# A change to a kernel

A Trainium2 kernel in Tile. Each change is traced through the code before it is run; then its result is given, and at the end why.

## The inputs

From the reference program:

~~~python
kernel_name = 'mk_conv_attn_hybrid_d2_conv_nchw128_04632b'
def setup_inputs(seed: int = 0):
    np.random.seed(seed)
    _w = jnp.asarray
    def _rec_inputs():
        import jax
        import jax.numpy as jnp
        _gk = jax.random.key(seed)
        x = -0.0005207 + 1.001 * jax.random.normal(jax.random.fold_in(_gk, 1), (4, 128, 64, 64), jnp.float32)
        return x
    x = _rec_inputs()
    def _L0_conv_setup():
        import jax, jax.numpy as jnp
        import numpy as np
        B, C, H, W = (4, 128, 64, 64)
        MEDIA_C = 64
        key = jax.random.key(seed)
        ks = jax.random.split(key, 5)
        return {'x': jax.random.normal(ks[0], (B, C, H, W), dtype=jnp.float32), 'wq': jax.random.normal(ks[1], (MEDIA_C, C), dtype=jnp.float32) * (1.0 / np.sqrt(C)), 'wk': jax.random.normal(ks[2], (MEDIA_C, C), dtype=jnp.float32) * (1.0 / np.sqrt(C)), 'wv': jax.random.normal(ks[3], (MEDIA_C, C), dtype=jnp.float32) * (1.0 / np.sqrt(C)), 'wo': jax.random.normal(ks[4], (C, MEDIA_C), dtype=jnp.float32) * (1.0 / np.sqrt(MEDIA_C))}
    _L0_conv_all = _L0_conv_setup()
    _L0_conv_in = {k: v for k, v in _L0_conv_all.items() if k in ('wq', 'wk', 'wv', 'wo', )}
    del _L0_conv_all
    def _L1_attn_setup():
        import jax, jax.numpy as jnp
        import numpy as np
        B, T, C = (4, 4096, 128)
        key = jax.random.key(seed)
        k1, k2, k3, k4 = jax.random.split(key, 4)
        x = jax.random.normal(k1, (B, T, C), dtype=jnp.float32)
        Wq = jax.random.normal(k2, (C, C), dtype=jnp.float32) * C ** (-0.5)
        Wk = jax.random.normal(k3, (C, C), dtype=jnp.float32) * C ** (-0.5)
        Wv = jax.random.normal(k4, (C, C), dtype=jnp.float32) * C ** (-0.5)
        return {'x': x, 'Wq': Wq, 'Wk': Wk, 'Wv': Wv}
    _L1_attn_all = _L1_attn_setup()
    _L1_attn_in = {k: v for k, v in _L1_attn_all.items() if k in ('Wq', 'Wk', 'Wv', )}
    del _L1_attn_all
    def _L1_ffn_setup():
        import jax, jax.numpy as jnp
        import numpy as np
        BN_EPS = 1e-05
        key = jax.random.key(seed)
        k1, k2, k3 = jax.random.split(key, 3)
        B, T, I, H = (64, 2048, 128, 128)
        x = jax.random.normal(k1, (B, T, I), dtype=jnp.float32)
        W = jax.random.normal(k2, (H, I), dtype=jnp.float32) * (1.0 / np.sqrt(I))
        V = jnp.linalg.qr(jax.random.normal(k3, (H, H), dtype=jnp.float32))[0]
        gamma = jnp.ones((H,), dtype=jnp.float32)
        beta = jnp.zeros((H,), dtype=jnp.float32)
        return {'x': x, 'W': W, 'V': V, 'gamma': gamma, 'beta': beta}
    _L1_ffn_all = _L1_ffn_setup()
    _L1_ffn_in = {k: v for k, v in _L1_ffn_all.items() if k in ('W', 'V', 'gamma', 'beta', )}
    del _L1_ffn_all
    return {
        "x": x,
        "L0_conv_wq": _L0_conv_in["wq"],
        "L0_conv_wk": _L0_conv_in["wk"],
        "L0_conv_wv": _L0_conv_in["wv"],
        "L0_conv_wo": _L0_conv_in["wo"],
        "L1_attn_Wq": _L1_attn_in["Wq"],
        "L1_attn_Wk": _L1_attn_in["Wk"],
        "L1_attn_Wv": _L1_attn_in["Wv"],
        "L1_ffn_W": _L1_ffn_in["W"],
        "L1_ffn_V": _L1_ffn_in["V"],
        "L1_ffn_gamma": _L1_ffn_in["gamma"],
        "L1_ffn_beta": _L1_ffn_in["beta"],
    }
~~~

## The kernel

This version passes the check below. Parts that the changes do not touch are left out, as marked.

~~~python
from contextlib import ExitStack
import concourse.bass as bass
import concourse.tile as tile
from concourse import mybir
from concourse.bass import ds, ts
from concourse.masks import make_causal_mask, make_identity
from concourse._compat import with_exitstack
F32 = mybir.dt.float32
AF = mybir.ActivationFunctionType
ALU = mybir.AluOpType
AX = mybir.AxisListType
PSUM = bass.MemoryType.PSUM
P = 128
BLK = 512
CHUNK = 1024
LN_EPS = 1e-5
BN_EPS = 1e-5
@with_exitstack
def general_path(
    ctx: ExitStack,
    tc: tile.TileContext,
    x: bass.AP,
# ... lines 23 to 34 left out
):
    nc = tc.nc
    B, C, N = x.shape
    M = c_wqT.shape[1]
    assert C == P and M == P // 2 and N % CHUNK == 0
    NT = N // P
    NB = N // BLK
    TPB = BLK // P
    const = ctx.enter_context(tc.tile_pool(name="const", bufs=1))
    xpool = ctx.enter_context(tc.tile_pool(name="x", bufs=1))
    xs = xpool.tile([P, B, N], F32, name="xs")
    def load(name, shape, *parts):
        t = const.tile(shape, F32, name=name)
        for dst, src in parts:
            nc.scalar.dma_start(out=dst(t), in_=src)
        return t
# ... lines 51 to 62 left out
    vf = load("vf", [P, P], (whole, f_vT))
    gamma = load("gamma", [P, 1], (whole, f_gamma))
    beta = load("beta", [P, 1], (whole, f_beta))
    ident = const.tile([P, P], F32, name="ident")
    make_identity(nc, ident)
    cmask = const.tile([P, P], F32, name="cmask")
    make_causal_mask(nc, cmask, mask_val=-1e30)
    avg = const.tile([P, P], F32, name="avg")
    nc.gpsimd.memset(avg, 1.0 / C)
    center = const.tile([P, P], F32, name="center")
    nc.vector.tensor_scalar(center, ident, 1.0 / C, None, ALU.subtract)
    def layernorm(b, ps_c, wk, use):
        live = {}
        for s in range(NB + 2):
            if s < NB:
                ps = ps_c.tile([P, 2, BLK], F32, tag="s", name="ln_ps")
                nc.tensor.matmul(ps[:, 0, :], lhsT=center, rhs=xs[:, b, ts(s, BLK)], start=True, stop=True)
                sq = wk.tile([P, BLK], F32, tag="ln_sq", name="ln_sq")
                nc.scalar.activation(sq, ps[:, 0, :], AF.Square)
                live[s] = (ps, sq)
            if 0 <= s - 1 < NB:
                ps, sq = live.pop(s - 1)
                nc.tensor.matmul(ps[:, 1, :], lhsT=avg, rhs=sq, start=True, stop=True)
                var = wk.tile([P, BLK], F32, tag="ln_var", name="ln_var")
                nc.vector.tensor_scalar(var, ps[:, 1, :], LN_EPS, None, ALU.add)
                nc.vector.reciprocal(var, var)
                nc.scalar.activation(var, var, AF.Sqrt)
# ... lines 90 to 94 left out
    with tc.tile_pool(name="qkv", bufs=2) as qkv, tc.tile_pool(name="work", bufs=2) as wk, tc.tile_pool(
        name="prob", bufs=3
    ) as prob, tc.tile_pool(name="probT", bufs=4) as probT, tc.tile_pool(
        name="stat", bufs=8
    ) as stat, tc.tile_pool(name="ps_s", bufs=2, space=PSUM) as ps_s, tc.tile_pool(
        name="ps_t", bufs=2, space=PSUM
    ) as ps_t, tc.tile_pool(name="ps_v", bufs=2, space=PSUM) as ps_v:
        def attention(rows, cols, v, dv, causal, finish):
            halves = dv == M
            items = []
            for i in range(NT):
                keys = (i + 1) * P if causal else N
                nch = -(-keys // CHUNK)
                items += [(i, c, min(CHUNK, keys - c * CHUNK), c == nch - 1) for c in range(nch)]
# ... lines 109 to 112 left out
            for s in range(len(items) + 6):
                if s < len(items):
                    i, c, w, last = items[s]
                    ps = ps_s.tile([P, 2, BLK], F32, tag="s", name="sc")
                    for h in range(-(-w // BLK)):
                        wh = min(BLK, w - h * BLK)
                        part = slice(h * M, h * M + M) if halves else slice(0, P)
                        diag = causal and last and (h + 1) * BLK >= w
                        nc.tensor.matmul(
                            ps[:, h, :wh],
# ... lines 123 to 127 left out
                        if diag:
                            nc.tensor.matmul(ps[:, h, wh - P : wh], lhsT=ident, rhs=cmask, start=False, stop=True)
                    sc = ps.rearrange("p a b -> p (a b)")[:, :w]
                    new = stat.tile([P, 1], F32, tag="neg", name="neg")
                    corr = None
                    if c == 0:
                        nc.vector.tensor_reduce(new, sc, AX.X, ALU.max, negate=True)
                    else:
                        mx = stat.tile([P, 1], F32, tag="mx", name="mx")
                        nc.vector.tensor_reduce(mx, sc, AX.X, ALU.max, negate=True)
                        nc.vector.tensor_tensor(new, mx, neg, ALU.min)
                        corr = stat.tile([P, 1], F32, tag="corr", name="corr")
                        nc.scalar.activation(corr, neg, AF.Exp, bias=new, scale=-1.0)
                    neg = new
                    p = prob.tile([P, CHUNK], F32, tag="p", name="p")
                    nc.scalar.activation(p[:, :w], sc, AF.Exp, bias=new)
                    state[s] = (p, corr)
                if 0 <= s - 2 < len(items):
                    i, c, w, last = items[s - 2]
                    p, corr = state[s - 2]
                    pts = []
                    for h in range(-(-w // BLK)):
                        n = min(TPB, w // P - h * TPB)
                        pt_ps = ps_t.tile([P, TPB, P], F32, tag="t", name="pt_ps")
                        for j in range(n):
                            nc.tensor.transpose(pt_ps[:, j, :], p[:, ts(h * TPB + j, P)], ident)
                        pt = probT.tile([P, TPB, P], F32, tag="pt", name="pt")
                        if h == 0:
                            nc.vector.tensor_copy(pt[:, :n, :], pt_ps[:, :n, :])
                        else:
                            nc.scalar.copy(pt[:, :n, :], pt_ps[:, :n, :])
                        pts += [pt[:, j, :] for j in range(n)]
                    state[s - 2] = (pts, corr)
                if 0 <= s - 3 < len(items):
                    i, c, w, last = items[s - 3]
                    pts, corr = state.pop(s - 3)
                    pv = ps_v.tile([P, BLK], F32, tag="v", name="pv")
# ... lines 165 to 172 left out
                    if c == 0:
                        acc = wk.tile([P, dv + 1], F32, tag="acc", name="acc")
                        nc.vector.tensor_copy(acc, pv[:, : dv + 1])
                    else:
                        nc.vector.scalar_tensor_tensor(
                            acc, in0=acc, scalar=corr, in1=pv[:, : dv + 1], op0=ALU.mult, op1=ALU.add
                        )
                    if last:
                        if i % TPB == 0:
                            grp = wk.tile([P, TPB, dv], F32, tag="grp", name="grp")
                        rec = stat.tile([P, 1], F32, tag="rec", name="rec")
# ... lines 184 to 190 left out
        def conv_layer(b):
            q = qkv.tile([P, N], F32, tag="q", name="q0")
            k = qkv.tile([P, N], F32, tag="k", name="k0")
            v = qkv.tile([P, NT, M + 1], F32, tag="v", name="v0")
            nc.gpsimd.memset(v[:, :, M : M + 1], 1.0)
            for blk in range(NB):
                xb = xs[:, b, ts(blk, BLK)]
                ps = ps_s.tile([P, 2, BLK], F32, tag="s", name="qk_ps")
# ... lines 199 to 202 left out
                vp = ps_t.tile([P, TPB, P], F32, tag="t", name="v_ps")
# ... lines 204 to 206 left out
            def finish(g, o):
                tp = ps_t.tile([P, TPB, P], F32, tag="t", name="oT_ps")
                for j in range(TPB):
                    nc.tensor.transpose(tp[:M, j, :], o[:, j, :], ident)
                oT = wk.tile([M, TPB, P], F32, tag="oT", name="oT")
                nc.scalar.copy(oT, tp[:M])
                op = ps_t.tile([P, BLK], F32, tag="t", name="o_ps")
                nc.tensor.matmul(op, lhsT=wo0, rhs=oT.rearrange("p a b -> p (a b)"), start=True, stop=True)
                xb = xs[:, b, ts(g, BLK)]
                nc.vector.tensor_tensor(xb, op, xb, ALU.add)
            attention(k, q, v, M, False, finish)
        def attn_layer(b):
            q = qkv.tile([P, N], F32, tag="q", name="q1")
            k = qkv.tile([P, N], F32, tag="k", name="k1")
            v = qkv.tile([P, NT, P + 1], F32, tag="v", name="v1")
            nc.gpsimd.memset(v[:, :, P : P + 1], 1.0)
            def project(blk, xhat):
                qp = ps_t.tile([P, BLK], F32, tag="t", name="q_ps")
                nc.tensor.matmul(qp, lhsT=wq1, rhs=xhat, start=True, stop=True)
                nc.scalar.mul(q[:, ts(blk, BLK)], qp, float(P) ** -0.5)
                kp = ps_t.tile([P, BLK], F32, tag="t", name="k_ps")
                nc.tensor.matmul(kp, lhsT=wk1, rhs=xhat, start=True, stop=True)
                nc.vector.tensor_copy(k[:, ts(blk, BLK)], kp)
                vp = ps_t.tile([P, TPB, P], F32, tag="t", name="v_ps")
                for j in range(TPB):
                    nc.tensor.matmul(vp[:, j, :], lhsT=xhat[:, ts(j, P)], rhs=wv1, start=True, stop=True)
                nc.scalar.copy(v[:, ts(blk, TPB), :P], vp)
            layernorm(b, ps_s, wk, project)
            def finish(g, o):
                tp = ps_t.tile([P, TPB, P], F32, tag="t", name="oT_ps")
                for j in range(TPB):
                    nc.tensor.transpose(tp[:, j, :], o[:, j, :], ident)
                xb = xs[:, b, ts(g, BLK)]
                nc.vector.tensor_tensor(xb, tp.rearrange("p a b -> p (a b)"), xb, ALU.add)
            attention(q, k, v, P, True, finish)
        for b in range(B):
# ... lines 243 to 245 left out
    with tc.tile_pool(name="wx", bufs=1) as wxp, tc.tile_pool(name="fwork", bufs=3) as wk:
        wx = wxp.tile([P, N, B], F32, name="wx")
        stats = wxp.tile([P, B * NB, nc.vector.BN_STATS_DIM], F32, name="stats")
        with tc.tile_pool(name="ps_ln", bufs=2, space=PSUM) as ps_ln, tc.tile_pool(
            name="ps_wx", bufs=3, space=PSUM
        ) as ps_wx:
            for b in range(B):
                def project(blk, xhat, b=b):
                    wp = ps_wx.tile([P, BLK], F32, tag="w", name="wx_ps")
                    nc.tensor.matmul(wp, lhsT=wf, rhs=xhat, start=True, stop=True)
                    nc.vector.bn_stats(stats[:, b * NB + blk, :], wp)
                    nc.scalar.copy(wx[:, ts(blk, BLK), b], wp)
                layernorm(b, ps_ln, wk, project)
        mv = wxp.tile([P, nc.vector.BN_AGGR_DIM], F32, name="mv")
        nc.vector.bn_aggr(mv, stats)
        scale = wxp.tile([P, 1], F32, name="scale")
        nc.vector.tensor_scalar(scale, mv[:, 1:2], BN_EPS, None, ALU.add)
        nc.vector.reciprocal(scale, scale)
        nc.scalar.activation(scale, scale, AF.Sqrt)
        nc.vector.tensor_tensor(scale, scale, gamma, ALU.mult)
        shift = wxp.tile([P, 1], F32, name="shift")
        nc.vector.tensor_tensor(shift, mv[:, 0:1], scale, ALU.mult)
        nc.vector.tensor_tensor(shift, beta, shift, ALU.subtract)
        STEPS = BLK // B
        with tc.tile_pool(name="ys", bufs=3) as ysp, tc.tile_pool(
            name="ps_y", bufs=2, space=PSUM
        ) as ps_y, tc.tile_pool(name="ps_o", bufs=2, space=PSUM) as ps_o:
            def preload(kb):
                wn = wk.tile([P, STEPS, B], F32, tag="wn", name="wn")
                nc.vector.tensor_scalar(wn, wx[:, ts(kb, STEPS), :], scale, shift, ALU.mult, ALU.add)
                ps = ps_y.tile([P, STEPS, B], F32, tag="y", name="y_ps")
                nc.tensor.matmul(ps, lhsT=ident, rhs=wn, start=True, stop=False, skip_group_check=True)
                return ps
            nblk = N // STEPS
            prev = None
            nxt = preload(0)
            for kb in range(nblk):
                ps = nxt
                y = ysp.tile([P, STEPS, B], F32, tag="y", name="y")
                for t in range(STEPS):
                    if prev is not None:
                        nc.tensor.matmul(
                            ps[:, t, :], lhsT=vf, rhs=prev, start=False, stop=t == STEPS - 1, skip_group_check=True
                        )
                    nc.scalar.activation(y[:, t, :], ps[:, t, :], AF.Sigmoid)
                    prev = y[:, t, :]
                    if t == STEPS // 2 and kb + 1 < nblk:
                        nxt = preload(kb + 1)
                o = ysp.tile([P, B, STEPS], F32, tag="o", name="o")
                nc.gpsimd.tensor_tensor(o, xs[:, :, ts(kb, STEPS)], y.rearrange("p t b -> p b t"), ALU.add)
                op = ps_o.tile([P, B, P], F32, tag="o", name="oT_ps")
                for b in range(B):
                    nc.tensor.transpose(op[:, b, :], o[:, b, :], ident)
                oT = ysp.tile([P, B, P], F32, tag="oT", name="oT")
                nc.vector.tensor_copy(oT, op)
                nc.sync.dma_start(out=out[:, ts(kb, STEPS), :].rearrange("b n c -> n b c"), in_=oT)
@with_exitstack
def fast_path(
# ... lines 304 to 320 left out
):
    nc = tc.nc
    B, C, N = x.shape
    M = c_wqT.shape[1]
    assert C == P and M == P // 2 and N % CHUNK == 0
    NT = N // P
    NB = N // BLK
    TPB = BLK // P
    SHIFT = 32.0
    LOW, HIGH = 1e-25, 1e25
    WARM, TOL, STEPS = 12, 1e-6, 16
    NCH = N // STEPS
    CPB = BLK // STEPS
    S = nc.vector.STREAM_SQUARE_SIZE
    Q = P // S
    const = ctx.enter_context(tc.tile_pool(name="const", bufs=1))
    xpool = ctx.enter_context(tc.tile_pool(name="x", bufs=1))
    dram = ctx.enter_context(tc.tile_pool(name="dram", bufs=1, space=bass.MemoryType.DRAM))
    dram2 = ctx.enter_context(tc.tile_pool(name="dram2", bufs=2, space=bass.MemoryType.DRAM))
    xs = xpool.tile([P, B, N], F32, name="xs")
    x2 = dram.tile([B, N, P], F32, name="x2")
    def load(engine, name, shape, *parts):
        t = const.tile(shape, F32, name=name)
        for dst, src in parts:
            engine.dma_start(out=dst(t), in_=src)
        return t
# ... lines 347 to 355 left out
    ident = const.tile([P, P], F32, name="ident")
    make_identity(nc, ident)
    ones = const.tile([P, 1], F32, name="ones")
    nc.gpsimd.memset(ones, 1.0)
    nshift = const.tile([P, 1], F32, name="nshift")
    nc.gpsimd.memset(nshift, -SHIFT)
    mhalf = const.tile([P, TPB], F32, name="mhalf")
    nc.gpsimd.memset(mhalf, -0.5)
    minus = const.tile([P, P], F32, name="minus")
    nc.vector.tensor_scalar(minus, ident, -1.0, None, ALU.mult)
    fold = const.tile([P, P], F32, name="fold")
    nc.vector.tensor_reduce(
        fold[:, :S], ident.rearrange("p (q r) -> p r q", r=S), AX.X, ALU.add
    )
    for q in range(1, Q):
        nc.vector.tensor_copy(fold[:, ts(q, S)], fold[:, :S])
    quarter = const.tile([P, TPB, Q], F32, name="quarter")
    for j in range(TPB):
        nc.vector.tensor_reduce(quarter[:, j], ident.rearrange("p (q r) -> p q r", r=S), AX.X, ALU.add)
    wf = const.tile([P, P], F32, name="wf")
    vf = const.tile([P, P], F32, name="vf")
    gamma = const.tile([P, 1], F32, name="gamma")
    beta = const.tile([P, 1], F32, name="beta")
    wo2 = load(nc.gpsimd, "wo2", [P, P], (top, c_woT), (bottom, c_woT))
    wqT = load(nc.gpsimd, "wqT", [P, P], (whole, a_wqT))
    wkT = load(nc.gpsimd, "wkT", [P, P], (whole, a_wkT))
    wv1 = load(nc.gpsimd, "wv1", [P, P], (whole, a_wv))
    good = const.tile([P, 1], F32, name="good")
    g1 = const.tile([P, P], F32, name="g1")
    recs = const.tile([P, 2, B, NT], F32, name="recs")
    stats = const.tile([P, B * NB - 1, nc.vector.BN_STATS_DIM], F32, name="stats")
    ends = const.tile([P, 9], F32, name="ends")
    nc.gpsimd.memset(ends[:, 0:1], float((B * NB - 1) * BLK))
    spare = const.tile([P, 1], F32, name="spare")
    def rsqrt(y, var, z):
        nc.gpsimd.tensor_tensor(y, var, mhalf[:, : y.shape[-1]], ALU.pow)
        nc.vector.tensor_tensor(z, y, y, ALU.mult)
        nc.vector.tensor_tensor(z, z, var, ALU.mult)
        nc.vector.tensor_scalar(z, z, -0.5, 1.5, ALU.mult, ALU.add)
        nc.vector.tensor_tensor(y, y, z, ALU.mult)
    with tc.tile_pool(name="batch", bufs=1) as batch, tc.tile_pool(name="rows", bufs=2) as rowp, tc.tile_pool(
        name="prob", bufs=4
    ) as prob, tc.tile_pool(name="work", bufs=2) as wk, tc.tile_pool(name="stat", bufs=4) as stat, tc.tile_pool(
        name="ps_s", bufs=2, space=PSUM
    ) as ps_s, tc.tile_pool(name="ps_a", bufs=1, space=PSUM) as ps_a, tc.tile_pool(
        name="ps_m", bufs=2, space=PSUM
    ) as ps_m:
        def misc(name):
            return ps_m.tile([P, BLK], F32, tag="m", name=name)
        wp = misc("warm_ps")
        for _ in range(12):
            nc.tensor.matmul(wp[:, :P], lhsT=ident, rhs=ident, start=True, stop=True)
        def form():
            gp = misc("g_ps")
            nc.tensor.matmul(gp[:, :P], lhsT=wqT, rhs=wkT, start=True, stop=True)
            nc.vector.tensor_copy(g1, gp[:, :P])
        def load_rest():
            for t, src in ((wf, f_wT), (vf, f_vT), (gamma, f_gamma), (beta, f_beta)):
                nc.gpsimd.dma_start(out=t, in_=src)
        class Batch:
            pass
# ... lines 417 to 419 left out
        def cols0(b, m):
            bt = bs[b]
            if m == 0:
                bt.kr = batch.tile([P, 2, N // 2], F32, tag="kr", name="kr")
                bt.swap = batch.tile([P, N // 2], F32, tag="swap", name="swap")
                bt.v = batch.tile([P, NT, M], F32, tag="v", name="v0")
            for h, w in enumerate((wqk, wkq)):
                ps = misc("kr_ps")
                nc.tensor.matmul(ps, lhsT=w, rhs=xs[:, b, ts(m + h * NB // 2, BLK)], start=True, stop=True)
                if h:
                    nc.scalar.copy(bt.kr[:, h, ts(m, BLK)], ps)
                else:
                    nc.vector.tensor_copy(bt.kr[:, h, ts(m, BLK)], ps)
                rows, keys = slice(M - h * M, P - h * M), slice(h * M, h * M + M)
                nc.sync.dma_start(out=bt.swap[keys, ts(m, BLK)], in_=bt.kr[rows, h, ts(m, BLK)])
        def vals0(b, m):
            ps = misc("v_ps")
            for h in range(2):
                nc.tensor.matmul(
                    ps[h * M : h * M + M], lhsT=wv0, rhs=xs[:, b, ts(m + h * NB // 2, BLK)], start=True, stop=True
                )
            vT = wk.tile([P, BLK], F32, tag="vT", name="vT")
            nc.scalar.copy(vT, ps)
            return vT
        def vals0_by_tokens(b, m, vT):
            ps = misc("vT_ps")
            for j in range(TPB):
                nc.tensor.transpose(ps[:, ts(j, P)], vT[:, ts(j, P)], ident)
            v = bs[b].v.rearrange("p (h t) c -> p t h c", h=2)[:, ts(m, TPB)]
            nc.scalar.copy(v, ps.rearrange("p (t h c) -> p t h c", h=2, c=M))
        def rows0(b, g):
            h, m = g // (NB // 2), g % (NB // 2)
            bt = bs[b]
            half = [bt.swap, bt.swap]
            half[1 - h] = bt.kr[:, h]
            bt.next.append([half[i][i * M : i * M + M, ts(m, BLK)] for i in range(2)])
        def tokens0(b, g):
            nc.sync.dma_start(
                out=xs[:, b, ts(g, BLK)].rearrange("p (j c) -> p j c", c=P),
                in_=xT[b, ts(g, BLK)].rearrange("(j p) c -> p j c", p=P),
            )
        def rows1(b, g):
            ps = misc("r_ps")
            nc.tensor.matmul(ps, lhsT=g1, rhs=bs[b].xhT[:, ts(g, BLK)], start=True, stop=True)
            r = rowp.tile([P, BLK], F32, tag="r", name="rows1")
            nc.vector.tensor_copy(r, ps)
            bs[b].next.append(r)
        def project(layer, b, g, agg, den):
            dp = misc("den_ps")
            rec = recs[:, layer, b, ts(g, TPB)]
            if layer:
                sq = wk.tile([P, TPB * Q, S], F32, tag="sq", name="sq")
                nc.vector.transpose(out=sq.rearrange("p a b -> p (a b)"), in_=den)
                part = stat.tile([P, TPB * Q], F32, tag="part", name="part")
                nc.vector.tensor_reduce(part, sq, AX.X, ALU.add)
                nc.tensor.matmul(dp[:, : TPB * Q], lhsT=fold, rhs=part, start=True, stop=True)
                own = stat.tile([P, TPB, Q], F32, tag="own", name="own")
                nc.vector.tensor_tensor(
                    own, dp[:, : TPB * Q].rearrange("p (j q) -> p j q", q=Q), quarter, ALU.mult
                )
                nc.vector.tensor_reduce(rec, own, AX.X, ALU.add)
            else:
                for j in range(TPB):
                    nc.tensor.transpose(dp[:, ts(j, P)], den[:, ts(j, P)], ident)
                nc.vector.tensor_reduce(rec, dp.rearrange("p (j k) -> p j k", k=P), AX.X, ALU.add)
            nc.vector.reciprocal(rec, rec)
            op = misc("o_ps")
            for j in range(TPB):
                nc.tensor.matmul(
                    op[:, ts(j, P)], lhsT=agg[:, ts(j, P)], rhs=wv1 if layer else wo2, start=True, stop=True
                )
            for j in range(TPB):
                t = xs[:, b, ds(g * BLK + j * P, P)]
                nc.vector.scalar_tensor_tensor(
                    t, in0=op[:, ts(j, P)], scalar=rec[:, j : j + 1], in1=t, op0=ALU.mult, op1=ALU.add
                )
        def normed(b, g, dst):
            st = stat.tile([P, TPB, nc.vector.BN_STATS_DIM], F32, tag="st", name="ln_st")
            mv = stat.tile([P, TPB, nc.vector.BN_AGGR_DIM], F32, tag="mv", name="ln_mv")
# ... lines 499 to 501 left out
            var = stat.tile([P, TPB], F32, tag="var", name="ln_var")
            nc.vector.tensor_scalar(var, mv[:, :, 1], LN_EPS, None, ALU.add)
            y = stat.tile([P, TPB], F32, tag="rstd", name="ln_rstd")
            rsqrt(y, var, stat.tile([P, TPB], F32, tag="z", name="ln_z"))
# ... lines 506 to 508 left out
                )
        def transposed(src, dst, name, engine):
            ps = misc(name)
            for j in range(TPB):
                nc.tensor.transpose(ps[:, ts(j, P)], src[:, j], ident)
            engine(dst, ps)
        def in_range():
            r = recs.rearrange("p l b t -> p (l b t)")
            r2 = wk.tile([P, BLK], F32, tag="den", name="r2")[:, : 2 * B * NT]
            nc.vector.tensor_scalar(r2, r, LOW, None, ALU.is_ge)
            nc.vector.tensor_scalar(r, r, HIGH, None, ALU.is_le)
            nc.vector.tensor_tensor(r, r, r2, ALU.mult)
            nc.vector.tensor_reduce(good, r, AX.X, ALU.add)
        def ahead():
            mv = stat.tile([P, nc.vector.BN_AGGR_DIM], F32, tag="mv1", name="mv1")
            nc.vector.bn_aggr(mv, stats)
            nc.vector.tensor_copy(ends[:, 1:2], mv[:, 0:1])
            nc.vector.tensor_tensor(ends[:, 2:3], mv[:, 1:2], ends[:, 0:1], ALU.mult)
        def finish0(b, g):
            agg, den = bs[b].agg, bs[b].den
            def norm():
                if g == 0:
                    bs[b].xh = batch.tile([P, NT, P], F32, tag="xh", name="xh")
                    bs[b].xhT = batch.tile([P, N], F32, tag="xhT", name="xhT")
                normed(b, g, bs[b].xh[:, ts(g, TPB)])
            yield 2, lambda: (project(0, b, g, agg, den), norm())
            fill.append(
                lambda: transposed(bs[b].xh[:, ts(g, TPB)], bs[b].xhT[:, ts(g, BLK)], "xhT_ps", nc.scalar.copy)
            )
        def finish1(b, g):
            agg, den = bs[b].agg, bs[b].den
            mem = {}
            final = b == B - 1 and g == NB - 1
            def warm(n, rhs):
                ps = ps_s.tile([P, 2 * BLK], F32, tag="s", name="warm_ps")
                for _ in range(n):
                    nc.tensor.matmul(ps[:, : BLK // 2].rearrange("p (a c) -> p a c", c=P) if len(rhs.shape) == 3 else ps[:, : BLK // 2], lhsT=ident, rhs=rhs, start=True, stop=True)
            def first():
                if final:
                    nc.scalar.activation(spare, agg[:, 0:1], AF.Sigmoid)
                project(1, b, g, agg, den)
                if final:
                    warm(9, agg[:, : BLK // 2])
                nc.sync.dma_start(
                    out=x2[b, ts(g, BLK)].rearrange("(j p) c -> p j c", p=P),
                    in_=xs[:, b, ts(g, BLK)].rearrange("p (j c) -> p j c", c=P),
                )
                mem["xh"] = wk.tile([P, TPB, P], F32, tag="xh2", name="xh2")
                normed(b, g, mem["xh"])
            def second():
                mem["xhT"] = wk.tile([P, BLK], F32, tag="xhT2", name="xhT2")
# ... lines 560 to 563 left out
                sq = wk.tile([P, Q, TPB, S], F32, tag="sqT", name="sqT")
# ... lines 565 to 567 left out
                by_c = dram2.tile([Q, S, Q, P], F32, tag="by_c", name="by_c")
# ... lines 569 to 572 left out
                    )
                nc.sync.dma_start(out=mem["xhT"], in_=by_c.rearrange("c r q k -> (c r) (q k)"))
            def third():
                wp = misc("wx_ps")
                nc.tensor.matmul(wp, lhsT=wf, rhs=mem["xhT"], start=True, stop=True)
                if b == B - 1 and g == NB - 1:
                    in_range()
                nc.vector.bn_stats(ends[:, 3:] if final else stats[:, b * NB + g], wp)
                if b == B - 1 and g == NB - 2:
                    ahead()
                to = xs[:, b, ts(g, BLK)]
                if final:
                    nc.scalar.copy(to.rearrange("p (s c) -> p s c", c=CPB), wp.rearrange("p (c s) -> p s c", s=STEPS))
                    warm(6, to[:, : BLK // 2])
                else:
                    nc.scalar.copy(
                        to.rearrange("p (s j q u) -> p s j q u", q=Q, j=TPB, s=STEPS),
                        wp.rearrange("p (q j u s) -> p s j q u", q=Q, j=TPB, s=STEPS),
                    )
            yield 1, first
            yield 3, second
            yield 1 if final else 4, third
        class Item:
            pass
        items, blocks = [], []
        def block(layer, b, g, pairs):
            blocks.append((layer, b, g))
            for k, tiles in enumerate(pairs):
                it = Item()
                it.layer, it.b, it.g, it.tiles = layer, b, g, tiles
                it.first, it.last = k == 0, k == len(pairs) - 1
                items.append(it)
        for b in range(B):
            for g in range(NB):
                block(0, b, g, [((t, 0, BLK), (t + NT // 2, 0, BLK)) for t in range(NT // 2)])
            for g in range(NB):
                full = [((t, 0, BLK), (t + 1, 0, BLK)) for t in range(0, TPB * g, 2)]
                d = [(TPB * g + r, r * P, BLK - r * P) for r in range(TPB)]
                block(1, b, g, full + [(d[0], d[1]), (d[2], d[3])])
        def scores(it):
            ps = ps_s.tile([P, 2 * BLK], F32, tag="s", name="s_ps")
# ... lines 614 to 616 left out
            for h, (t, q0, n) in enumerate(it.tiles):
                if it.layer == 0:
                    part = slice(h * M, h * M + M)
                    for c in range(2):
                        nc.tensor.matmul(
                            ps[c * M : c * M + M, off : off + n],
                            lhsT=bs[it.b].kr[part, h, ds(t % (NT // 2) * P + c * M, M)],
                            rhs=rows[h],
                            start=True,
                            stop=True,
                        )
                else:
                    lhsT, rhs = bs[it.b].xhT[:, ts(t, P)], rows[:, q0:]
                    nc.tensor.matmul(ps[:, off : off + n], lhsT=lhsT, rhs=rhs, start=True, stop=True)
                it.at.append((t, q0, n, off))
                off += n
            it.p = prob.tile([P, 2 * BLK], F32, tag="p", name="p")
            if it.layer == 0:
                nc.scalar.activation(it.p[:, :off], ps[:, :off], AF.Exp, bias=nshift)
            else:
                nc.scalar.activation(it.p[:, :off], ps[:, :off], AF.Exp, scale=float(P) ** -0.5)
                for t, q0, n, o in it.at:
                    if t >= TPB * it.g:
                        nc.gpsimd.affine_select(
                            out=it.p[:, o : o + P],
                            in_=it.p[:, o : o + P],
# ... lines 643 to 648 left out
        def sums(it):
            if it.first:
                bs[it.b].dsum = wk.tile([P, 2, BLK], F32, tag="dsum", name="dsum")
            it.den = den = bs[it.b].dsum
            if all(n == BLK for _, _, n, _ in it.at):
                flat = den.rearrange("p a b -> p (a b)")
                if it.first:
                    nc.vector.tensor_copy(flat, it.p)
                else:
                    nc.vector.tensor_tensor(flat, flat, it.p, ALU.add)
                return
            for h, (t, q0, n, o) in enumerate(it.at):
                if it.first:
                    if q0:
                        nc.gpsimd.memset(den[:, h, :q0], 0.0)
                    nc.vector.tensor_copy(den[:, h, q0:], it.p[:, o : o + n])
                else:
                    nc.vector.tensor_tensor(den[:, h, q0:], den[:, h, q0:], it.p[:, o : o + n], ALU.add)
        def values(it):
            bt = bs[it.b]
            if it.first:
                bt.acc = ps_a.tile([P, 2, BLK], F32, tag="a", name="acc")
            for h, (t, q0, n, o) in enumerate(it.at):
                if it.layer == 0:
                    for r in range(2):
                        part = slice(r * M, r * M + M)
                        nc.tensor.matmul(
# ... lines 676 to 678 left out
                            start=it.first,
                            stop=it.last,
                        )
                else:
                    nc.tensor.matmul(
                        bt.acc[:, 0, q0:],
                        lhsT=bt.xh[:, t],
                        rhs=it.p[:, o : o + n],
                        start=it.first and h == 0,
                        stop=it.last and h == 1,
                    )
            if it.last:
                bt.agg = wk.tile([P, BLK], F32, tag="agg", name="agg")
                if it.layer == 0:
                    half = wk.tile([P, 2, BLK], F32, tag="half", name="half")
                    nc.scalar.copy(half, bt.acc)
                    nc.vector.tensor_tensor(bt.agg, half[:, 0], half[:, 1], ALU.add)
                else:
                    nc.scalar.copy(bt.agg, bt.acc[:, 0])
                bt.den = wk.tile([P, BLK], F32, tag="den", name="den")
                nc.vector.tensor_tensor(bt.den, it.den[:, 0], it.den[:, 1], ALU.add)
        waiting = []
        fill = []
        def push(slot, chain):
            step = next(chain, None)
            if step:
                waiting.append((slot + step[0], step[1], chain))
        def keys(b, m):
            mem = []
            return [
                lambda: cols0(b, m),
                lambda: mem.append(vals0(b, m)),
                lambda: vals0_by_tokens(b, m, mem[0]),
            ]
        parts = [keys(0, m) for m in range(NB // 2)]
        for task in parts[0][:2] + parts[1][:1] + parts[0][2:]:
            task()
        SKEW = 2
        side = parts[1][1:] + parts[2] + parts[3] + [form]
        def rows():
            if blocks:
                layer, b, g = blocks.pop(0)
                (rows1 if layer else rows0)(b, g)
                if layer == 0:
                    started.append((b, g))
        def tokens():
            while started:
                b, g = started.pop(0)
                tokens0(b, g)
                if g == 2 and b + 1 < B:
                    nc.gpsimd.tensor_copy(
                        xs[:, b + 1].rearrange("p (k n) -> p k n", n=CHUNK)[:, :, 0], bs[b].agg[:, : N // CHUNK]
                    )
                    for k in range(N // CHUNK):
                        nc.sync.dma_start(out=xs[:, b + 1, ts(k, CHUNK)], in_=x[b + 1, :, ts(k, CHUNK)])
# ... lines 734 to 736 left out
        for s in range(len(items) + SKEW + 16):
            if s < len(items):
                it = items[s]
                if it.first:
                    bs[it.b].rows = bs[it.b].next.pop(0)
                    if it.layer and it.g == 1 and it.b + 1 < B:
                        for m in range(NB // 2):
                            side += keys(it.b + 1, m)
                scores(it)
            if 0 <= s - SKEW < len(items):
                it = items[s - SKEW]
                values(it)
                if it.last:
                    rows()
                    tokens()
                    if fill:
                        fill.pop(0)()
                    push(s, (finish1 if it.layer else finish0)(it.b, it.g))
            if s < len(items):
                sums(items[s])
            due = [w for w in waiting if w[0] <= s]
            if due:
# ... lines 759 to 761 left out
                push(s, w[2])
            elif side:
                side.pop(0)()
                if not side and items[s].b == 0 and items[s].layer == 0:
                    tokens()
                    load_rest()
        assert not waiting and not side and not fill
    with tc.tile_pool(name="xr", bufs=1) as xrp, tc.tile_pool(name="y", bufs=2) as yp, tc.tile_pool(
        name="ps_y", bufs=1, space=PSUM
    ) as ps_y, tc.tile_pool(name="ps_r", bufs=4, space=PSUM) as ps_r:
        HALVES = NCH // P
        by_chunk = lambda t: t.rearrange("b (h q s) c -> b h q s c", q=P, s=STEPS)
        xr = xrp.tile([P, B, HALVES, STEPS, P], F32, name="xr")
        for b in range(B):
            for h in range(HALVES):
                nc.sync.dma_start(out=xr[:, b, h], in_=by_chunk(x2)[b, h])
        mv = xrp.tile([P, nc.vector.BN_AGGR_DIM], F32, name="mv")
        nc.vector.bn_aggr(mv, ends)
        scale = xrp.tile([P, 1], F32, name="scale")
        var = xrp.tile([P, 1], F32, name="var")
        nc.vector.tensor_scalar(var, mv[:, 1:2], BN_EPS, None, ALU.add)
        rsqrt(scale, var, xrp.tile([P, 1], F32, name="z"))
        nc.vector.tensor_tensor(scale, scale, gamma, ALU.mult)
        shift = xrp.tile([P, 1], F32, name="shift")
        nc.vector.tensor_tensor(shift, mv[:, 0:1], scale, ALU.mult)
        nc.vector.tensor_tensor(shift, beta, shift, ALU.subtract)
        by_step = xs.rearrange("p b (g s c) -> p b s g c", s=STEPS, c=CPB)
        start = xrp.tile([P, B, NCH + 1], F32, name="start")
        nc.gpsimd.memset(start[:, :, 0:1], 0.0)
        prev = [None] * B
        grid = lambda t: t.rearrange("p (g c) -> p g c", c=CPB)
        pair = lambda t: t.rearrange("p (h q) -> p h q", q=P)
        assert HALVES * TPB == NB
        early = xrp.tile([P, B, TPB, NCH], F32, name="early")
        late = xs.rearrange("p b (r h k q) -> p b k r h q", h=HALVES, r=TPB, q=P)
        def states(b, s):
            return pair(early[:, b, s]) if s < TPB else late[:, b, s // TPB - 1, s % TPB]
        def step(b, s):
            wx = by_step[:, b, s % STEPS]
            if s == -1:
                y = start[:, b, 1:]
            elif s < 0:
                y = yp.tile([P, NCH], F32, tag=f"y{b}", name="y")
            else:
                y = states(b, s)
            if prev[b] is None:
                nc.scalar.activation(grid(y), wx, AF.Sigmoid, scale=scale, bias=shift)
            else:
                ps = ps_y.tile([P, NCH], F32, tag=f"y{b}", name="y_ps")
                nc.tensor.matmul(ps if s < 1 else pair(ps), lhsT=vf, rhs=prev[b], start=True, stop=True)
                z = yp.tile([P, NCH], F32, tag=f"z{b}", name="z")
                nc.vector.scalar_tensor_tensor(
                    grid(z), in0=wx, scalar=scale, in1=grid(ps), op0=ALU.mult, op1=ALU.add
                )
                nc.scalar.activation(y, z if s < 0 else pair(z), AF.Sigmoid, bias=shift)
            prev[b] = start[:, b, :NCH] if s == -1 else y
        for s in range(-WARM, STEPS):
            for b in range(B):
                step(b, s)
        def residual(b):
            for h in range(HALVES):
                for s0 in range(0, STEPS, TPB):
                    part = slice(s0 - TPB, s0 + TPB)
                    ps = ps_r.tile([P, TPB, P], F32, tag="r", name="yT_ps")
                    for j in range(TPB):
                        nc.tensor.transpose(ps[:, j], states(b, s0 + j)[:, h], ident)
                    t = xr[:, b, h, ds(s0, TPB)]
                    nc.vector.tensor_tensor(t, t, ps, ALU.add)
                    if s0 % (2 * TPB):
                        nc.sync.dma_start(out=by_chunk(out)[b, h, :, part], in_=xr[:, b, h, part])
        for b in range(B - 1):
            residual(b)
        gap = xrp.tile([P, B], F32, name="gap")
        for b in range(B):
            ps = ps_y.tile([P, NCH], F32, tag=f"y{b}", name="gap_ps")
            nc.tensor.matmul(pair(ps), lhsT=ident, rhs=prev[b], start=True, stop=False)
            nc.tensor.matmul(ps, lhsT=minus, rhs=start[:, b, 1:], start=False, stop=True)
            sq = yp.tile([P, NCH], F32, tag=f"y{b}", name="sq")
            nc.scalar.activation(sq, ps, AF.Square, accum_out=gap[:, b : b + 1])
        count = xrp.tile([P, B + 1], F32, name="count")
        nc.vector.tensor_scalar(count[:, :B], gap, TOL * TOL, None, ALU.is_le)
        nc.vector.tensor_copy(count[:, B:], good)
        total = xrp.tile([P, 1], F32, name="total")
        nc.vector.tensor_reduce(total, count, AX.X, ALU.add)
        tp = ps_y.tile([1, 1], F32, tag="y0", name="tp")
        nc.tensor.matmul(tp, lhsT=total, rhs=ones, start=True, stop=True)
        nc.vector.tensor_scalar(flag, tp, P * (B + 2 * B * NT) - 0.5, None, ALU.is_lt)
        residual(B - 1)
def kernel(
# ... lines 851 to 862 left out
):
# ... lines 864 to 866 left out
    x = np.asarray(x)
    b, c, h, w = x.shape
    def flipped(a):
        return np.ascontiguousarray(np.asarray(a).T)
# ... lines 871 to 886 left out
    }
    nc = bacc.Bacc("TRN2", target_bir_lowering=False, num_devices=1)
    ins = {
        n: nc.dram_tensor(n, a.shape, mybir.dt.from_np(a.dtype), kind="ExternalInput").ap() for n, a in arrays.items()
    }
    y = nc.dram_tensor("out_x", (b, h * w, c), F32, kind="ExternalOutput").ap()
    layer0 = [ins[n] for n in ("in_x", "in_c_wqT", "in_c_wkT", "in_c_wvT", "in_c_woT")]
    ffn = [ins[n] for n in ("in_f_wT", "in_f_vT", "in_f_gamma", "in_f_beta")]
    with tile.TileContext(nc) as tc:
        with tc.tile_pool(name="flag", bufs=1) as fp:
            flag = fp.tile([1, 1], mybir.dt.int32, name="flag")
# ... lines 898 to 905 left out
~~~

## The check

Each version is built for the chip and then run in the instruction-level simulator with its race detector on. The run must end, and the outputs must be finite and agree with the reference within bounds. A version can fail by a data race, a semaphore race, a deadlock, NaN or inf, wrong values, a read of memory that it has not written, or a refusal by the build. The simulator fills memory that was never written with NaN and refuses most reads of bytes that still belong to an earlier tile. Tile gives a tile its slot at its first write; tiles of one tag take their slots in the order in which the code first writes them, while other ready work may be reordered; a deadlock over slots is found when the kernel is built. The race detector takes semaphore waits and drains, with what follows from them, as order. Queue order serves between TensorE's matmuls and transposes, except in the row-tile case below; on another engine it does not order a compute instruction's write after an earlier compute instruction's read, whatever the distance. It also counts as data races, when nothing orders them, two engines on one PSUM bank and 32-partition quadrant, reads included; two matmuls from different row tiles of one tiling mode into one bank and quadrant; and two Pool instructions in which different Q7 cores both read or both write the same 16 partitions, the cores being counted from each operand's start partition. A wait on an engine's compute instruction covers its earlier compute instructions. Most reads of SBUF or PSUM bytes last written under another tensor's name are refused, padding included.

## Change 1, to the kernel above

~~~diff
--- before.py
+++ after.py
@@ -328,7 +328,7 @@
     TPB = BLK // P
     SHIFT = 32.0
     LOW, HIGH = 1e-25, 1e25
-    WARM, TOL, STEPS = 12, 1e-6, 16
+    WARM, TOL, STEPS = 11, 1e-6, 16
     NCH = N // STEPS
     CPB = BLK // STEPS
     S = nc.vector.STREAM_SQUARE_SIZE
@@ -380,12 +380,15 @@
     wqT = load(nc.gpsimd, "wqT", [P, P], (whole, a_wqT))
     wkT = load(nc.gpsimd, "wkT", [P, P], (whole, a_wkT))
     wv1 = load(nc.gpsimd, "wv1", [P, P], (whole, a_wv))
-    good = const.tile([P, 1], F32, name="good")
+    good = const.tile([P, 2], F32, name="good")
     g1 = const.tile([P, P], F32, name="g1")
     recs = const.tile([P, 2, B, NT], F32, name="recs")
     stats = const.tile([P, B * NB - 1, nc.vector.BN_STATS_DIM], F32, name="stats")
     ends = const.tile([P, 9], F32, name="ends")
     nc.gpsimd.memset(ends[:, 0:1], float((B * NB - 1) * BLK))
+    point5 = const.tile([P, 1], F32, name="point5")
+    nc.gpsimd.memset(point5, 0.5)
+    v_half = const.tile([P, 1], F32, name="v_half")
     spare = const.tile([P, 1], F32, name="spare")
     def rsqrt(y, var, z):
         nc.gpsimd.tensor_tensor(y, var, mhalf[:, : y.shape[-1]], ALU.pow)
@@ -405,6 +408,10 @@
         wp = misc("warm_ps")
         for _ in range(12):
             nc.tensor.matmul(wp[:, :P], lhsT=ident, rhs=ident, start=True, stop=True)
+        def form_half():
+            hp = misc("h_ps")
+            nc.tensor.matmul(hp[:, 0:1], lhsT=vf, rhs=point5, start=True, stop=True)
+            nc.vector.tensor_copy(v_half, hp[:, 0:1])
         def form():
             gp = misc("g_ps")
             nc.tensor.matmul(gp[:, :P], lhsT=wqT, rhs=wkT, start=True, stop=True)
@@ -512,13 +519,14 @@
             for j in range(TPB):
                 nc.tensor.transpose(ps[:, ts(j, P)], src[:, j], ident)
             engine(dst, ps)
-        def in_range():
+        def in_range(last):
             r = recs.rearrange("p l b t -> p (l b t)")
-            r2 = wk.tile([P, BLK], F32, tag="den", name="r2")[:, : 2 * B * NT]
+            r = r[:, -TPB:] if last else r[:, :-TPB]
+            r2 = wk.tile([P, BLK], F32, tag="den", name="r2")[:, : r.shape[-1]]
             nc.vector.tensor_scalar(r2, r, LOW, None, ALU.is_ge)
             nc.vector.tensor_scalar(r, r, HIGH, None, ALU.is_le)
             nc.vector.tensor_tensor(r, r, r2, ALU.mult)
-            nc.vector.tensor_reduce(good, r, AX.X, ALU.add)
+            nc.vector.tensor_reduce(good[:, 1:2] if last else good[:, 0:1], r, AX.X, ALU.add)
         def ahead():
             mv = stat.tile([P, nc.vector.BN_AGGR_DIM], F32, tag="mv1", name="mv1")
             nc.vector.bn_aggr(mv, stats)
@@ -576,10 +584,11 @@
                 wp = misc("wx_ps")
                 nc.tensor.matmul(wp, lhsT=wf, rhs=mem["xhT"], start=True, stop=True)
                 if b == B - 1 and g == NB - 1:
-                    in_range()
+                    in_range(True)
                 nc.vector.bn_stats(ends[:, 3:] if final else stats[:, b * NB + g], wp)
                 if b == B - 1 and g == NB - 2:
                     ahead()
+                    in_range(False)
                 to = xs[:, b, ts(g, BLK)]
                 if final:
                     nc.scalar.copy(to.rearrange("p (s c) -> p s c", c=CPB), wp.rearrange("p (c s) -> p s c", s=STEPS))
@@ -765,6 +774,7 @@
                 if not side and items[s].b == 0 and items[s].layer == 0:
                     tokens()
                     load_rest()
+                    form_half()
         assert not waiting and not side and not fill
     with tc.tile_pool(name="xr", bufs=1) as xrp, tc.tile_pool(name="y", bufs=2) as yp, tc.tile_pool(
         name="ps_y", bufs=1, space=PSUM
@@ -785,6 +795,8 @@
         shift = xrp.tile([P, 1], F32, name="shift")
         nc.vector.tensor_tensor(shift, mv[:, 0:1], scale, ALU.mult)
         nc.vector.tensor_tensor(shift, beta, shift, ALU.subtract)
+        shift_half = xrp.tile([P, 1], F32, name="shift_half")
+        nc.vector.tensor_tensor(shift_half, shift, v_half, ALU.add)
         by_step = xs.rearrange("p b (g s c) -> p b s g c", s=STEPS, c=CPB)
         start = xrp.tile([P, B, NCH + 1], F32, name="start")
         nc.gpsimd.memset(start[:, :, 0:1], 0.0)
@@ -805,7 +817,7 @@
             else:
                 y = states(b, s)
             if prev[b] is None:
-                nc.scalar.activation(grid(y), wx, AF.Sigmoid, scale=scale, bias=shift)
+                nc.scalar.activation(grid(y), wx, AF.Sigmoid, scale=scale, bias=shift_half)
             else:
                 ps = ps_y.tile([P, NCH], F32, tag=f"y{b}", name="y_ps")
                 nc.tensor.matmul(ps if s < 1 else pair(ps), lhsT=vf, rhs=prev[b], start=True, stop=True)
@@ -838,7 +850,7 @@
             nc.tensor.matmul(ps, lhsT=minus, rhs=start[:, b, 1:], start=False, stop=True)
             sq = yp.tile([P, NCH], F32, tag=f"y{b}", name="sq")
             nc.scalar.activation(sq, ps, AF.Square, accum_out=gap[:, b : b + 1])
-        count = xrp.tile([P, B + 1], F32, name="count")
+        count = xrp.tile([P, B + 2], F32, name="count")
         nc.vector.tensor_scalar(count[:, :B], gap, TOL * TOL, None, ALU.is_le)
         nc.vector.tensor_copy(count[:, B:], good)
         total = xrp.tile([P, 1], F32, name="total")
~~~

### Trace

1. Hunks in order.
 - `WARM` 12 to 11: the range of the final scan.
 - `good` [P,1] to [P,2]; new const tiles `point5`, `v_half`, each [P,1].
 - `form_half`: one `misc` PSUM tile (tag "m", 2 slots), one matmul, one copy.
 - `in_range(last)`: splits the columns of `recs`; `r2` has tag "den"; writes one column of `good`.
 - `third`: calls `in_range(True)` at g=7 and `in_range(False)` at g=6 of batch 3.
 - `form_half()` after `load_rest()`.
 - `shift_half` in `xrp`, used as the bias of the first scan step.
 - `count` [P,B+1] to [P,B+2].

2. Scan range. B=4, N=4096, STEPS=16, NCH=256. `range(-11, 16)` begins at s=-11. `s % STEPS` is 5, so `wx` is token 5 of each chunk. `prev[b] is None` holds, so the ScalarE activation writes a `yp` tile with tag y{b}. At s=-10 the index is 6, and the matmul reads that tile. At s=-1 the index is 15, and y is `start[:, b, 1:]`, 256 columns; then prev becomes `start[:, b, :NCH]`. Column 0 comes from the memset and columns 1 to 255 from this step. At s=0 the index is 0. The trip s=-5 uses index 11. No index depends on 12 anywhere else. One fewer trip shifts the slot parity of tags y{b} and z{b}, but only the previous y is live at each step, so two slots serve.

3. Does the half state enter rightly? Later steps compute `vf`^T·prev + scale·wx, then the sigmoid with bias `shift`. The first step should add `vf`^T·0.5. `form_half` computes `matmul(hp[:, 0:1], lhsT=vf, rhs=point5)` with the same lhsT, K=128, one output column per partition. `shift_half` adds it to `shift` per channel. The algebra matches, and the bias is a [P,1] SBUF operand. Only this guess uses it. Chunk 0 keeps its true initial zero through `start[:, :, 0:1]`.

4. Is convergence after 11 steps enough? The sigmoid slope is at most 0.25 and V is orthogonal, so the error norm shrinks by at least 4 per step: 0.25^11 is about 2.4e-7. A starting error near 0.2 per element gives about 5e-8, and over 256 chunks (root 16) under 8e-7 even at the maximum slope. That is far below any output tolerance. The gap test against `TOL * TOL` still compares the last state with `start`. Should it reject, `flag` becomes 1; what the flag selects stands in left-out lines. The output error stays tiny in either case.

5. Who writes `vf` before `form_half`? `load_rest` issues `nc.gpsimd.dma_start(out=t, in_=src)` for `vf`, and `form_half()` is the next statement. The Trainium skill says that a DMA's full semaphore count is what shows landed data; the framework generates that wait from the tile access. `point5` is memset on GpSimd into SBUF, a legal target. Is the branch taken once? `side` empties for the first time in batch 0, layer 0, and refills only at `it.layer and it.g == 1`, so later emptyings fail the layer-0 condition. The initial side list has 2+3+3+1=9 entries, and layer 0 of batch 0 has 8·16=128 items, so it does empty there even with due tasks interposed.

6. PSUM of `form_half`. `misc` gives a whole bank. The earlier tile of tag "m" is `g_ps`, read by a copy issued before; the one before that came from `vals0_by_tokens`, read by its ScalarE copy. Both are released without anything later, so no slot cycle arises. The matmul has start=True and writes column 0 only; the VectorE copy reads column 0 only and waits for the matmul. The next user of the bank waits for that copy. The neighbouring TensorE instructions are full-row matmuls in other tiles, and the wait for `vf` only delays the queue. The DMA depends on no later matmul, since `vf` had no earlier access.

7. The split of `recs`. The flat length is 2·4·32=256. `r[:, -TPB:]` is columns 252 to 255: layer 1, batch 3, t=28..31, which is exactly g=7. `r[:, :-TPB]` is 0 to 251. Do negative bounds resolve? The printed code has no other negative slice bound on an access pattern. With ordinary Python slice meaning the shapes are 4 and 252; a small uncertainty about the builder remains. `r.shape[-1]` is taken after the slice, so `r2` matches in both calls.

8. Is `in_range(False)` too early or destructive? It runs in `third` of g=6; `first` of g=6 ran `project(1, 3, 6, ...)`, which wrote columns 248 to 251. All earlier blocks were projected before. The in-place `is_le` overwrites reciprocals whose readers, the `scalar_tensor_tensor` calls in `project`, were traced earlier. g=7's `project` writes and reads only 252 to 255, whichever comes first. `in_range(True)` comes in `third` of g=7, after its `first`. No read finds an unwritten column.

9. Tag "den", 2 slots. Sequence: den6, r2(False), den7, r2(True). `third` of g=6 is due 1+3+4=8 slots after the block ends, while g=7 has 14+2=16 items, so r2(False) precedes den7. It takes the slot of den5, whose project is done. den7 takes den6's, read last in g=6's `first`. r2(True) takes r2(False)'s. Were left-out scheduling lines to put r2(False) after den7, it would take den6's slot, also free.

10. `wp` in `third` of g=6: bn_stats on VectorE reads it, then `ahead()` and the new VectorE work touch SBUF only, then ScalarE copies `wp`. The two reads of one bank are ordered by the bank tracking; the insertion adds no PSUM access.

11. The counts. `good[:, 0:1]` reaches 252 and `good[:, 1:2]` reaches 4. `count[:, B:]` is [P,2], matching `good`; the reduce over 6 columns gives 4+256=260. The threshold is 128·260-0.5=33279.5 and the good total is 33280, so `is_lt` gives 0. Both columns of `good` are written before the copy, and the const pool is still open.

12. Space. The main phase holds xs 65536, batch 65536, rows 4096, prob 16384, work 2·22528=45056, together 196608 bytes. Visible const tiles, including the seven loaded matrices, come to about 8.6 KB, and stat to 4·384=1536. The sum is near 206,800 of about 212,800; the change adds 64 bytes (`good` stays inside its 32-byte padding). Part of the const loads is left out, so the total is approximate, with growth negligible. The tail phase adds 32 bytes to about 100 KiB beside xs.

13. Weighing. No fault found. The riskiest new access is the early, in-place pass over `recs[:, :-TPB]`, closed by `project(1, b, g, agg, den)` in `first` of g=6 before `third`. The residue is the negative slice bound and the left-out lines. The forecast is that the version passes.

Verdict before the run: it passes the check (chance of passing: 90 in 100).

### Result

The version passed the check. It also gave the right result on a Trainium2 chip.

## Why change 1 passed

A near version read memory that it had not written, or went out of bounds:

~~~text
RuntimeError: Attempt to read data for sbuf tensor vf_111 (id: 19) accessed memory that's uninitialized
~~~

From that version to this one:

~~~diff
--- before.py
+++ after.py
@@ -724,5 +724,5 @@
             task()
         SKEW = 2
-        side = parts[1][1:] + parts[2] + parts[3] + [form, form_half]
+        side = parts[1][1:] + parts[2] + parts[3] + [form]
         def rows():
             if blocks:
@@ -775,4 +775,5 @@
                     tokens()
                     load_rest()
+                    form_half()
         assert not waiting and not side and not fill
     with tc.tile_pool(name="xr", bufs=1) as xrp, tc.tile_pool(name="y", bufs=2) as yp, tc.tile_pool(
~~~

The easiest place to break is the first read of `vf`. `vf = const.tile(...)` writes nothing; its only writer is `load_rest`, through `nc.gpsimd.dma_start(out=t, in_=src)`. `form_half` reads all of it as `lhsT=vf`.

The near version queued `form_half` as the last entry of `side`. The scheduling loop calls `load_rest()` only after `side.pop(0)()` has left `side` empty, so the popped `form_half` emitted its matmul first. The message names this: "sbuf tensor vf_111 ... uninitialized". The simulator's rule, which decides the case, is that the bytes of a matmul's `lhsT` must be written before they are read. Dependency tracking cannot supply a write that the code places later.

Here `form_half()` stands directly after `load_rest()`, so the matmul has an earlier DMA to depend on and waits for it. The DMA skill page says only the full completion count shows landed data.

`side` starts with 2+3+3+1=9 entries. With no task due before the first block ends, they run in trips 0 to 8 of batch 0, layer 0, so the branch is taken. `v_half` is thus written long before `shift_half` reads it.

The early range test is also sound: it takes columns 0 to 251 after block 6 wrote 248 to 251, leaving 252 to 255 for the last block. The maximum count remains 128·260=33280, above the threshold 33279.5.

The trace in hindsight. The forecast was right. Step 5 decided it: it named the DMA that writes `vf`, placed `form_half()` after it and showed that the branch is taken. One remark is false: step 6 calls the neighbouring TensorE instructions full-row matmuls, but the layer-0 `scores` matmuls of the next trip take their operands from 64 partitions, `part = slice(h * M, h * M + M)`. Its conclusion stands, because those matmuls write tiles of `ps_s`, never the bank of `h_ps`. The recount gives the same 9 side entries, 252 and 4 columns, 33280, and 196608 bytes. Step 13 ranked the early pass over `recs` as riskiest, while the near version broke on `vf`, which step 5 had closed. The pass settles step 7's doubt about negative slice bounds, and shows that the partly unseen space total in step 12 fits. Step 9 rested on partly left-out scheduling lines and covered both orders. What the flag selects, in step 4, remains unseen.

To carry over. When a change adds an early computation on a weight whose load is deferred, find the statement that issues the load and check that the new read is traced after it. For a task queue whose emptying triggers the load, count the entries and see on which side of the trigger the reader runs.
